# A change to a kernel

A Trainium2 kernel in raw Bass. Each change is traced through the code before it is run; then its result is given, and at the end why.

## The inputs

From the reference program:

~~~python
kernel_name = 'mk_audio_tower_d1_tok_audfeat768_r4_b19ad9'
~~~

The reference program's inputs, by name, type and shape:

~~~text
x: float32 [32, 125, 192]
L0_tok_w: float32 [192, 1]
L0_tok_b: float32 [1]
L0_attn_w_qkv: float32 [576, 192]
L0_attn_b_qkv: float32 [576]
L0_attn_w_proj: float32 [192, 192]
L0_attn_b_proj: float32 [192]
L0_attn_sw_qkv: float32 [576]
L0_attn_sw_proj: float32 [192]
L0_attn_s_a1: float32 [1]
L0_attn_s_attn: float32 [1]
L0_attn_s_a2: float32 [1]
L0_attn_s_a3: float32 [1]
L0_ffn_scale: float32 [192]
L0_ffn_gate_w: float32 [16, 192]
L0_ffn_gate_b: float32 [16]
L0_ffn_w1: float32 [16, 192, 384]
L0_ffn_b1: float32 [16, 384]
L0_ffn_w2: float32 [16, 192, 192]
L0_ffn_b2: float32 [16, 192]
~~~

## The kernel

This version passes the check below. Parts that the changes do not touch are left out, as marked.

~~~python
from contextlib import ExitStack
import numpy as np
import concourse.bass as bass
from concourse import mybir
ALU = mybir.AluOpType
ACT = mybir.ActivationFunctionType
AX = mybir.AxisListType.X
F32 = mybir.dt.float32
F16 = mybir.dt.float16
BF16 = mybir.dt.bfloat16
I8 = mybir.dt.int8
I16 = mybir.dt.int16
I32 = mybir.dt.int32
U16 = mybir.dt.uint16
B, N, C = 32, 125, 192
KEEP = 88
H, DH = 12, 16
E, FF = 16, 192
T = B * KEEP
TT = T // 128
NQ = B // 4
NT = 3 * NQ
MAIN = 96
TAIL = 32
HC = 3
CA, CB = 128, C - 128
XS = 16.0
WS = 64.0
LN_EPS = 1e-5
C0 = 0.35815147
TINY = 2.0 ** -60
# ... lines 32 to 34 left out
def audio_tower(nc, x, tok_w, tok_b, w_qkv, b_qkv, w_proj, b_proj, sw_qkv, sw_proj, s_a1, s_attn,
                s_a2, s_a3, ffn_scale, gate_w, gate_b, w1, b1, w2, b2, out):
    ctx = ExitStack()
    with ctx:
# ... lines 39 to 61 left out
        xT = carve([3, 4 * MAIN], F16, 2)
        qk8 = carve([6, 384], I8, 1)
# ... lines 64 to 66 left out
        vacc = carve([2, C], F32, 4)
# ... lines 68 to 74 left out
        fwT = sb("fwT", [MAIN, T], F16)
        gws = sb("gws", [128, 4, E], F16)
        stage = sb("stage", [128, 2, 1536], F32)
        S_u = sb("S_u", [128, H, KEEP], I8)
        S_w = sb("S_w", [128, H, KEEP], U16)
# ... lines 80 to 82 left out
        S_sq = sb("S_sq", [128, H, KEEP], F32)
        S_e = sb("S_e", [128, H, KEEP], F32)
# ... lines 85 to 90 left out
        pTs = sb("pTs", [128, H, 128], BF16)
# ... lines 92 to 99 left out
        idf = sb("idf", [128, 128], F32)
        idh = sb("idh", [128, 128], F16)
        idb = sb("idb", [128, 128], BF16)
        ones = sb("ones", [128, 128], F32)
        lower = sb("lower", [N, N], F32)
        iota = sb("iota", [N, MAIN], F32)
        score = sb("score", [N, B], F32)
        scoreb = sb("scoreb", [N, B], F32)
        rank = sb("rank", [N, B], F32)
        sc = sb("sc", [128, 8], F32)
        inv = sb("inv", [128, 4], F32)
        kf = sb("kf", [128, 24], F32)
        ki = sb("ki", [128, 4], I32)
        one_row = sb("one_row", [128, 1], F32)
        one_ws = sb("one_ws", [128, 1], F32)
        qkA = sb("qkA", [128, 6], F32)
        qkB = sb("qkB", [128, 6], F32)
        sw_n = sb("sw_n", [MAIN, 8], F32)
        isw_n = sb("isw_n", [MAIN, 8], F32)
        vA = sb("vA", [128, C], F32)
        vB = sb("vB", [128, C], F32)
        pA = sb("pA", [128, C], F32)
        pB = sb("pB", [128, C], F32)
# ... lines 123 to 125 left out
        mv2 = sb("mv2", [128, NT, 2], F32)
        rs = sb("rs", [128, 6, NT], F32)
        b2s = sb("b2s", [MAIN, C], F16)
# ... lines 129 to 138 stand in the diff
        pick = [buf[0:N, :, :].rearrange("p a b -> p (a b)").bitcast(F32)[:, 0:4 * MAIN].rearrange("p (b n) -> p b n", b=4)
                for buf in (S_pow, S_p)]
        used[0] = 0
# ... lines 142 to 145 left out
        aw = [carve([2, 2 * FF], F16, 2) for _ in range(2)]
        aT = [carve([2, 384], F16, 2) for _ in range(2)]
# ... lines 148 to 164 left out
        fwide = S_sq[:, :, :].rearrange("p a b -> p (a b)")[:, 0:TT * 48].bitcast(F16).rearrange("p (t r) -> p t r", t=TT)
        extra = sb("extra", [128, 3 * E + C], F32)
        stb = sb("stb", [128, NT, 6], F32)
        pS = pb("pS", [128, 4, 512], F32)
        pP = pb("pP", [128, 2, 1024], BF16)
        pO = pb("pO", [128, 512], F32)
        pX = pb("pX", [128, 512], F32)
        proj_ps = pP[:, 1, 512:896].bitcast(F32)
        s_all = pS[:, :, 0:HC * KEEP]
        u_all = S_u[:, :, :].rearrange("p (j c) m -> p j (c m)", j=4)
# ... lines 175 to 183 stand in the diff
        hid_ps = [pS[:, 0:2, 0:2 * FF], pS[:, 2:4, 0:2 * FF]]
        aT_ps = [b[:, 0:384].bitcast(F16).rearrange("p (e n) -> p e n", e=2) for b in (pX, pO)]
        sum_ps = [pP[:, i, :].bitcast(F32)[:, 0:C] for i in range(2)]
        names = """tok_loaded small_loaded pads_zeroed nat_loaded nat8 nat_wide zeroed wt_ps wt_done consts
            iota_ready masks_ready
            scored score_ready diag_ready bcast tied ranked picked gathered evac_x stat_a stat_b var1 root1 rstd1
            norm1 high1 low1 pool_steps xT_tail xr_filled xr_drained qk_cast v_8 v_cast
            scores_ready u_ready max_ready w_ready g_ready rho_ready pow_ready sq_ready e_ready
            sum_ready sum1_ready ln_ready y_ready ratio_ready rb_ready p_ready pT_ready pTs_ready o_ready
            o8_ready oq_ready proj_ready pr_a pr_b resid stats2
# ... lines 194 to 201 left out
        stage_loaded = [sem(f"stage_loaded{i}") for i in range(2)]
# ... lines 203 to 205 left out
        K_UQ, K_X, K_IX, K_GB, K_C, K_NB2, K_KK, K_CO, K_TINY, K_LNE = range(10)
        def k(col):
            return kf[:, col:col + 1]
# ... lines 209 to 310 left out
        def _(pool):
            pool.memset(qkA[:, :], 0.0).then_inc(s["pads_zeroed"], 1)
            pool.memset(qkB[:, :], 0.0).then_inc(s["pads_zeroed"], 1)
            pool.memset(extra[:, :], 0.0).then_inc(s["extra_zero"], 1)
            for t in (idf, idh, idb):
# ... lines 316 to 319 left out
            for t in (idf, idh, idb):
                pool.affine_select(out=t[:, :], in_=t[:, :], compare_op=ALU.not_equal, fill=1.0, base=0,
                                   pattern=[[-1, 128]], channel_multiplier=1).then_inc(s["masks_ready"], 1)
            pool.affine_select(out=lower[:, :], in_=lower[:, :], compare_op=ALU.is_gt, fill=0.0, base=0,
                               pattern=[[-1, N]], channel_multiplier=1).then_inc(s["masks_ready"], 1)
            pool.iota(iota[:, :], [[1, MAIN]], base=0, channel_multiplier=0,
# ... lines 326 to 338 stand in the diff
                                                    (gws[0:CB, 3, :], extra[0:CB, E:2 * E], gws[0:CB, 2, :]),
                                                    (gws[96:128, 3, :], extra[96:128, 2 * E:3 * E], gws[96:128, 3, :]),
                                                    (b2s[64:MAIN, :], extra[64:MAIN, 3 * E:], b2s[64:MAIN, :]))):
                    pool.wait_ge(s["extra_low"], done)
                    pool.tensor_tensor(dst, a, b, ALU.subtract).then_inc(s["extra_low"], 1)
            def low_expert(m, e, r, half):
                st, done = stage_in[r][:, half, :], m * 10 + 5 * half
                pool.wait_ge(s["stage_high"], m * 3 + 3)
                for k_, (rows, kind, ws, at, width) in enumerate(((slice(0, 128), 0, w1s, 0, 384), (slice(0, CB), 2, w1s, 384, 384),
                                                                  (slice(96, 128), 3, w1s, 1152, 384), (slice(0, 128), 0, w2s, 768, C),
                                                                  (slice(0, CB), 2, w2s, 960, C))):
                    if k_ or half:
# ... lines 351 to 370 stand in the diff
                low_halves(pool, xw, xn, s["low1"])
            def settled():
                pool.sem_inc(s["pool_steps"], 1)
            def cast_qk(q, r):
                for c in range(2 * HC):
                    pool.wait_ge(s["xr_drained"], 11 * q + (4 + c))
                    settled()
                    pool.tensor_copy((qT, kT)[c // HC][r][:, c % HC, :], qk8[:, c, :]).then_inc(s["qk_cast"], 1)
            def cast_v(q, r, h):
                pool.wait_ge(s["v_8"], 2 * q + (h + 1))
                settled()
                for b in range(2):
                    pool.tensor_copy(vq[r][:, 2 * h + b, :, 0:DH],
                                     v8[0:MAIN, 2 * h + b, :].rearrange("p (h d) -> p h d", d=DH)).then_inc(s["v_cast"], 1)
# ... lines 385 to 389 left out
            def slot(st, n, q):
                i, rn = st % 3, (st // 3 + 1) % 2
                if 2 <= st <= NT + 1:
                    pool.wait_ge(s["o8_ready"], n - 1)
                    if st >= 3:
# ... lines 395 to 411 stand in the diff
                    if i == 2:
                        cast_v(q + 1, rn, 0)
                        cast_v(q + 1, rn, 1)
                if i == 2 and st // 3 + 2 < NQ:
                    low_x(q + 2)
            tile_slots(pool, slot)
            for q in range(NQ):
# ... lines 419 to 422 left out
            pool.wait_ge(s["fw_high"], 2)
            pool.tensor_tensor(fwide[:, :, 32:32 + E], fw2[:, :, :], fwide[:, :, 0:E],
                               ALU.subtract).then_inc(s["fw_low"], 1)
# ... lines 426 to 441 stand in the diff
                               ACT.Copy).then_inc(s["stage_high"], 1)
                act.wait_ge(s["stage_scaled"], m + 1)
                act.activation(w2s[:, 0:4:2, bass.ds(e, 2), :].rearrange("p k e f -> p e k f"),
                               stage_in[r][:, :, 768:1152].rearrange("p e (k f) -> p e k f", k=2),
                               ACT.Copy).then_inc(s["stage_high"], 1)
            def high_w1(e, r):
# ... lines 448 to 478 stand in the diff
                act.activation(u_all, s_all, ACT.Identity, scale=k(K_UQ)).then_inc(s["u_ready"], 1)
# ... lines 480 to 486 stand in the diff
                i, nxt = st % 3, st // 3 + 1 < NQ
                if st < NT:
                    act.wait_ge(s["w_ready"], n + 1)
                    act.wait_ge(s["pow_ready"], n)
                    act.activation(S_g[:, :, :], S_w[:, :, :], ACT.Identity, scale=k(K_IX),
                                   bias=k(K_GB)).then_inc(s["g_ready"], 1)
                if nxt and i == 1:
                    quant_qk(q + 1, 0)
                if st < NT - 1:
                    quant_scores(n + 1)
                if nxt and i == 1:
                    quant_qk(q + 1, 1)
                if 2 <= st <= NT + 1:
                    act.wait_ge(s["o_ready"], n - 1)
# ... lines 501 to 510 stand in the diff
                        act.wait_ge(s["ratio_ready"], n)
                    act.activation(S_sq[:, :, :], S_rho[:, :, :], ACT.Square, bias=k(K_NB2)).then_inc(s["sq_ready"], 1)
                if nxt and i == 1:
                    quant_qk(q + 1, 2)
                if 1 <= st <= NT:
# ... lines 516 to 518 left out
                    act.activation(pTs[0:KEEP, 0:8, :].rearrange("p h n -> p (h n)"), pP[0:KEEP, 0, :],
                                   ACT.Copy).then_inc(s["pTs_ready"], 1)
                    act.wait_ge(s["pT_ready"], 2 * n)
                    act.activation(pTs[0:KEEP, 8:12, :].rearrange("p h n -> p (h n)"), pP[0:KEEP, 1, 0:512],
                                   ACT.Copy).then_inc(s["pTs_ready"], 1)
                if nxt and i == 1:
                    quant_qk(q + 1, 3)
                    quant_qk(q + 1, 4)
# ... lines 527 to 533 stand in the diff
                if nxt and i == 1:
                    quant_qk(q + 1, 5)
                if st < NT:
                    act.wait_ge(s["ln_ready"], n + 1)
                    act.activation(S_sq[:, :, :], S_sq[:, :, :], ACT.Exp, scale=-1.0).then_inc(s["y_ready"], 1)
# ... lines 539 to 543 left out
            for q in range(NQ):
# ... lines 545 to 547 left out
                act.activation(tw[:, :, 0:C], ts_[:, :, :], ACT.Copy).then_inc(s["high2"], 1)
# ... lines 549 to 552 left out
            for col in (0, 64):
                act.activation(fwide[:, :, col:col + E], fw2[:, :, :], ACT.Copy).then_inc(s["fw_high"], 1)
            for g in range(3):
                act.wait_ge(s["fwT_filled"], g + 1)
                m = min(8, TT - 8 * g)
                act.activation(fwT[:, 1024 * g:1024 * g + 128 * m], fwT_psum[g][:, 0:128 * m],
                               ACT.Copy).then_inc(s["fwT_ready"], 1)
            def pair(st, p, it):
# ... lines 561 to 571 left out
                if 2 <= st <= 8 * TT + 1:
# ... lines 573 to 575 left out
                    act.activation(aT[r], aT_ps[r], ACT.Copy).then_inc(s["aTs_ready"], 1)
            pair_slots(act, pair)
        @block.vector
        def _(dve):
            chain = [0]
            def link(ins):
                chain[0] += 1
                ins.then_inc(s["dve_chain"], 1)
                dve.wait_ge(s["dve_chain"], chain[0])
            dve.wait_ge(s["tok_loaded"], 16)
            for b in range(B):
# ... lines 587 to 590 left out
                dve.tensor_tensor_reduce(junk[b % 10], x_in[:, b, :], wtok[:, :], 1.0, 0.0, ALU.mult, ALU.add,
# ... lines 592 to 594 left out
            dve.tensor_scalar(scoreb[:, :], score[:, :], sc[0:N, 0:1], None, ALU.add).then_inc(s["score_ready"], 1)
            link(dve.reciprocal(inv[:, :], sc[:, 1:5]))
            link(dve.reciprocal(isw_n[:, :], sw_n[:, :]))
            dve.wait_ge(s["nat_loaded"], 32)
            for j in range(6):
# ... lines 600 to 641 stand in the diff
                    n = 3 * q + i
                    if n >= 3:
                        dve.wait_ge(s["stat_b"], n - 2)
                    dve.bn_stats(st6[:, i, :], xsel[:, n, :]).then_inc(s["stat_a"], 1)
                for i in range(3):
                    n = 3 * q + i
                    dve.wait_ge(s["stat_a"], n + 1)
                    dve.bn_aggr(mv[:, n, :], st6[:, i, :]).then_inc(s["stat_b"], 1)
            dve.wait_ge(s["masks_ready"], 5)
            for g in range(NQ):
                dve.wait_ge(s["bcast"], g + 1)
                for j in range(4):
                    b = 4 * g + j
                    if b >= 5:
                        dve.wait_ge(s["ranked"], b - 4)
                    dve.scalar_tensor_tensor(junk[b % 5][:, 0:N], bc_ps[g % 2][0:N, j, :], scoreb[:, b:b + 1],
                                             lower[:, :], ALU.is_equal, ALU.mult).then_inc(s["tied"], 1)
                for j in range(4):
                    b = 4 * g + j
                    dve.wait_ge(s["tied"], b + 1)
# ... lines 662 to 677 stand in the diff
            link(dve.reciprocal(rs[:, 2, :], rs[:, 1, :]))
            link(dve.tensor_scalar(rs[:, 3, :], rs[:, 2, :], XS, None, ALU.mult))
            def norm_x(q):
                for i in range(3):
                    if i == 0:
                        dve.wait_ge(s["low1"], 2 * q)
                    dve.tensor_scalar(xn[:, i, :], xsel[:, 3 * q + i, :], mv[:, 3 * q + i, 0:1],
                                      rs[:, 3, bass.ds(3 * q + i, 1)], ALU.subtract, ALU.mult).then_inc(s["norm1"], 1)
            def evac_xT(q, i):
# ... lines 687 to 696 stand in the diff
                if not first:
                    dve.wait_ge(s["v_cast"], 4 * q + (2 * h - 2))
                dve.tensor_tensor(v8[0:MAIN, 2 * h:2 * h + 2, :], vacc[0:MAIN],
                                  vB[0:MAIN, :].unsqueeze(1).broadcast_to([MAIN, 2, C]), ALU.add).then_inc(s["v_8"], 1)
            dve.wait_ge(s["gathered"], NQ)
            norm_x(0)
# ... lines 703 to 709 stand in the diff
                i, nxt = st % 3, st // 3 + 1 < NQ
                m = n - 3
                if st < NT:
# ... lines 713 to 718 left out
                    dve.scalar_tensor_tensor(S_w[:, :, :], S_u[:, :, :], k(K_C),
                                             negmx[:, :].unsqueeze(2).broadcast_to([128, H, KEEP]), ALU.add,
                                             ALU.add).then_inc(s["w_ready"], 1)
                if st >= 3:
                    dve.wait_ge(s["proj_ready"], n - 2)
                    dve.tensor_tensor(pr[:, :], proj_ps, pA[:, :], ALU.mult).then_inc(s["pr_a"], 1)
# ... lines 725 to 746 left out
                if st >= 3:
                    dve.wait_ge(s["pr_a"], n - 2)
                    dve.tensor_tensor(pr8[:, :], pr[:, :], pB[:, :], ALU.add).then_inc(s["pr_b"], 1)
                if st < NT:
                    dve.wait_ge(s["g_ready"], n + 1)
                    dve.wait_ge(s["sq_ready"], n)
                    dve.scalar_tensor_tensor(S_rho[:, :, :], S_g[:, :, :], k(K_X), S_w[:, :, :], ALU.mult,
                                             ALU.subtract).then_inc(s["rho_ready"], 1)
                    dve.wait_ge(s["e_ready"], n)
# ... lines 756 to 765 stand in the diff
                    dve.tensor_scalar(stg[:, :, 0:1152], stg[:, :, 0:1152], WS, None, ALU.mult).then_inc(s["stage_scaled"], 1)
                if nxt and i == 2:
                    quant_v(q + 1, 0, False)
                    scale_v(q + 1, 1)
                if st >= 3:
                    dve.wait_ge(s["pr_b"], n - 2)
                    dve.scalar_tensor_tensor(xsel[:, m, :], pr8[:, :], sc[:, 4:5], xsel[:, m, :], ALU.mult,
                                             ALU.add).then_inc(s["resid"], 1)
                if nxt and i == 2:
                    quant_v(q + 1, 1, False)
                if i == 2 and st // 3 + 2 < NQ:
# ... lines 777 to 780 left out
                if st < NT:
# ... lines 782 to 789 left out
                    dve.tensor_reduce(esum[:, :], S_e[:, :, :], AX, ALU.add).then_inc(s["sum_ready"], 1)
# ... lines 791 to 795 left out
            for n in range(NT):
                ins = dve.bn_aggr(mv2[:, n, :], stb[:, n, :])
# ... lines 798 to 851 left out
            for t in range(TT):
                ins = dve.max(best[:, t, :], gates[:, t, 0:E])
# ... lines 854 to 858 left out
            for t in range(TT):
                ins = dve.match_replace(out=marked[:, t, :], in_to_replace=keep4[:, t, :], in_values=gates[:, t, :],
# ... lines 861 to 879 left out
            def pair(st, p, it):
# ... lines 881 to 901 left out
                if st < 8 * TT:
                    if st >= 2:
                        dve.wait_ge(s["a_ready"], 2 * p - 2)
                    dve.tensor_scalar(lin[r], hid_ps[r][:, :, FF:2 * FF], -6.0 * XS * WS, 8.0 * XS * WS, ALU.max,
# ... lines 906 to 912 left out
            dve.wait_ge(s["fwT_ready"], 3)
            pair_slots(dve, pair)
            finish_tile(1, TT - 1, TT // 2 - 1)
# ... lines 916 to 932 stand in the diff
                    pe.wait_ge(s["evac_x"], g - 1)
                for i in range(3):
                    pe.matmul(xsel_ps[g % 2][0:MAIN, i, :], pick[g % 2][:, i, :], x_in[:, 4 * g + i, :],
                              start=True, stop=True)
# ... lines 937 to 943 stand in the diff
                    pe.wait_ge(s["ranked"], 4 * (g - 1))
# ... lines 945 to 953 stand in the diff
                pe.wait_ge(s["xr_drained"], 11 * q + i)
                src = xw[:, i, :]
# ... lines 956 to 974 stand in the diff
                pe.wait_ge(s["u_ready"], n)
                for c in range(HC):
                    for rows, at, m, b in ((slice(0, MAIN), MAIN * i, MAIN, i),
                                           (slice(MAIN, 128), 3 * MAIN + TAIL * i, TAIL, 3)):
                        for j in range(4):
                            blk = slice(32 * j, 32 * j + 32)
                            ins = pe.matmul(pS[rows, j, KEEP * c:KEEP * c + KEEP], qT[r][blk, c, at:at + m],
                                            kT[r][blk, c, MAIN * b:MAIN * b + KEEP], start=True, stop=True)
                ins.then_inc(s["scores_ready"], 1)
            pe.wait_ge(s["low1"], 2)
# ... lines 985 to 993 stand in the diff
                if nxt and i == 1:
                    project_qk(q + 1, 0)
                if nxt and i == 2:
                    project_v(q + 1, 0)
# ... lines 998 to 1000 left out
                if nxt and i == 0:
                    pe.wait_ge(s["low1"], 2 * (q + 1) + 2)
# ... lines 1003 to 1007 left out
                if 1 <= st <= NT:
# ... lines 1009 to 1011 left out
                    for h in range(8):
                        ins = pe.transpose(pP[0:KEEP, 0, 128 * h:128 * h + 128], S_p[:, h, :].bitcast(BF16), idb[:, :])
                    ins.then_inc(s["pT_ready"], 1)
                    if st >= 3:
                        pe.wait_ge(s["pr_a"], n - 2)
                    for h in range(8, 12):
                        ins = pe.transpose(pP[0:KEEP, 1, 128 * (h - 8):128 * (h - 8) + 128], S_p[:, h, :].bitcast(BF16),
# ... lines 1019 to 1026 left out
                if 2 <= st <= NT + 1:
# ... lines 1028 to 1031 left out
                    for c in range(HC):
                        ins = pe.matmul(proj_ps, oq[:, 128 * c:128 * c + 128], WpT[:, c, :],
                                        start=c == 0, stop=c == HC - 1)
                    ins.then_inc(s["proj_ready"], 1)
                if 1 <= st <= NT:
# ... lines 1037 to 1042 left out
                    for c in range(HC):
                        for j in range(4):
                            for b, lo, hi in ((ip, 0, MAIN), (3, MAIN, 128)):
                                ins = pe.matmul(pO[32 * j:32 * j + 32, 128 * c + lo:128 * c + hi],
# ... lines 1047 to 1055 left out
            for q in range(NQ):
                pe.wait_ge(s["low2"], 2 * q + 2)
                for i in range(3):
# ... lines 1059 to 1061 left out
                    src, dst = tw[:, i, :], tT_ps[n % 2]
# ... lines 1063 to 1069 left out
            for t in range(TT):
                cols = slice(128 * t, 128 * t + 128)
                for n, (lhs, kind) in enumerate(((tT[:, 0, cols], 0), (tT[:, 0, cols], 1), (tT[:, 1, cols], 0),
                                                 (tT[:, 2, cols], 2), (tE[:, cols], 3))):
                    ins = pe.matmul(gate_psum[:, t, :], lhs, gws[:, kind, :], start=n == 0, stop=n == 4)
            ins.then_inc(s["gate_filled"], 1)
            pe.wait_ge(s["fw_low"], 1)
            for t in range(TT):
                ins = pe.transpose(fwT_psum[t // 8][:, 128 * (t % 8):128 * (t % 8) + 128], fwide[:, t, :], idh[:, :])
# ... lines 1079 to 1082 left out
            def pair(st, p, it):
                r = st % 2
                if st < 8 * TT:
# ... lines 1086 to 1089 left out
                    for e in range(2):
                        ee = 2 * (st % 8) + e
                        for n, (lhs, kind) in enumerate(((tT[:, 0, bass.ts(t, 128)], 0), (tT[:, 0, bass.ts(t, 128)], 1),
                                                         (tT[:, 1, bass.ts(t, 128)], 0), (tT[:, 2, bass.ts(t, 128)], 2),
                                                         (tE[:, bass.ts(t, 128)], 3))):
                            ins = pe.matmul(hid_ps[r][:, e, :], lhs, w1s[:, kind, ee, :], start=n == 0, stop=n == 4)
                    ins.then_inc(s["h_ready"], 1)
                if 2 <= st <= 8 * TT + 1:
# ... lines 1098 to 1101 left out
                    for e in range(2):
                        src = aw[r][:, e, :]
                        dst = aT_ps[r][:, e, :].rearrange("p (k n) -> p k n", k=3)
                        pe.transpose(dst[:, 0, :], src[:, 0:CA], idh[:, :])
                        pe.transpose(dst[:, 1, :], src[:, 256:384], idh[:, :])
                        ins = pe.transpose(dst[:, 2, :], src[:, CA:CA + 128], idh[:, :])
                    ins.then_inc(s["aT_filled"], 1)
                if st >= 3:
# ... lines 1110 to 1116 left out
                    for e in range(2):
                        ee = 2 * (pst % 8) + e
                        src = aT[1 - r][:, e, :].rearrange("p (k n) -> p k n", k=3)
                        last = pst % 8 == 7 and e == 1
                        for n, (lhs, kind, rows) in enumerate(((0, 0, 128), (0, 1, 128), (1, 0, 128), (2, 2, 128),
                                                               (2, 3, CB))):
                            ins = pe.matmul(sum_ps[tpar], src[0:rows, lhs, :], w2s[0:rows, kind, ee, :], start=False,
# ... lines 1124 to 1148 left out
~~~

## The check

Each version is built for the chip and then run in the instruction-level simulator with its race detector on. The run must end, and the outputs must be finite and agree with the reference within bounds. A version can fail by a data race, a semaphore race, a deadlock, NaN or inf, wrong values, a read of memory that it has not written, or a refusal by the build. The simulator fills memory that was never written with NaN and refuses most reads of bytes that still belong to an earlier tile.

## Change 1, to the kernel above

~~~diff
--- before.py
+++ after.py
@@ -129,10 +129,10 @@
         stage_in = [stage, tT[:, :, :].rearrange("p a b -> p (a b)").bitcast(F32)[:, 0:3072].rearrange("p (e x) -> p e x", e=2)]
         w_nat = tE[0:MAIN, :].bitcast(F32)[:, 0:6 * C].rearrange("p (j c) -> p j c", j=6)
         wp_nat = fwT[:, :].bitcast(F32)[:, 0:2 * C].rearrange("p (j c) -> p j c", j=2)
-        w_i8 = S_sq[0:MAIN, :, :].rearrange("p a b -> p (a b)")[:, 0:6 * C // 4].bitcast(I8).rearrange("p (j c) -> p j c", j=6)
-        wp_i8 = S_sq[0:MAIN, :, :].rearrange("p a b -> p (a b)")[:, 300:300 + 2 * C // 4].bitcast(I8).rearrange("p (j c) -> p j c", j=2)
-        w_wide = S_e[0:MAIN, :, :].rearrange("p a b -> p (a b)")[:, 0:6 * 128].bitcast(F16).rearrange("p (j c) -> p j c", j=6)
-        wp_wide = pTs[0:MAIN, :, :].rearrange("p a b -> p (a b)")[:, 0:768].rearrange("p (j h d) -> p j h d", j=2, h=H)
+        w_i8 = fwT[:, :].bitcast(I8)[:, 1536:1536 + 6 * C].rearrange("p (j c) -> p j c", j=6)
+        wp_i8 = fwT[:, :].bitcast(I8)[:, 2688:2688 + 2 * C].rearrange("p (j c) -> p j c", j=2)
+        w_wide = pTs[0:MAIN, :, :].rearrange("p a b -> p (a b)").bitcast(F16).rearrange("p (j c) -> p j c", j=6)
+        wp_wide = S_w[0:MAIN, :, :].rearrange("p a b -> p (a b)").bitcast(BF16)[:, 0:768].rearrange("p (j h d) -> p j h d", j=2, h=H)
         junk = [buf[0:N, :, :].rearrange("p a b -> p (a b)")[:, C * i:C * i + C] for buf in (S_sq, S_e) for i in range(5)]
         diag = [buf[0:N, :, :].rearrange("p a b -> p (a b)").bitcast(F32)[:, 0:4 * N].rearrange("p (b n) -> p b n", b=4)
                 for buf in (S_g, S_rho, S_rb, S_ratio)]
@@ -175,9 +175,11 @@
         xsel_ps = [pS[:, 2 * i:2 * i + 2, :].rearrange("p b (t c) -> p (b t) c", t=2)[:, 0:3, 0:C] for i in range(2)]
         bc_ps = [pO[:, 0:4 * N].rearrange("p (b n) -> p b n", b=4), pX[:, 0:4 * N].rearrange("p (b n) -> p b n", b=4)]
         wT_ps = [pP[:, i, :].bitcast(F16) for i in range(2)]
-        wpT_ps = pO[:, :].bitcast(BF16)[:, 0:HC * C].rearrange("p (c n) -> p c n", c=HC)
+        wpT_ps = pS[:, 3, :].bitcast(BF16)[:, 0:HC * C].rearrange("p (c n) -> p c n", c=HC)
         xT_ps = pX[:, 0:C].bitcast(F16).rearrange("p (k n) -> p k n", k=3)
         v_ps = pX[0:MAIN, 0:2 * C].rearrange("p (b c) -> p b c", b=2)
+        first_ps = [pX] + [pS[:, j, :] for j in range(4)] + [pO]
+        v_first = [bank[0:MAIN, 0:2 * C].rearrange("p (b c) -> p b c", b=2) for bank in (pX, pS[:, 0, :])]
         tT_ps = [b[:, 0:C].bitcast(F16).rearrange("p (k n) -> p k n", k=3) for b in (pX, pO)]
         gate_psum = pP[:, 0, :].bitcast(F32)[:, 0:TT * E].rearrange("p (t e) -> p t e", t=TT)
         fwT_psum = [pS[:, i, :].bitcast(F16)[0:MAIN, :] for i in range(3)]
@@ -326,13 +328,6 @@
                       allow_small_or_imprecise_dtypes=True).then_inc(s["masks_ready"], 1)
             for t in (WA, WD, stage[:, :, 1152:1536], stage_in[1][:, :, 1152:1536], vq[0], vq[1], wp_wide):
                 pool.memset(t[tuple([slice(None)] * len(t.shape))], 0.0).then_inc(s["zeroed"], 1)
-            pool.wait_ge(s["zeroed"], 7)
-            pool.wait_ge(s["nat8"], 8)
-            pool.tensor_copy(w_wide[:, :, 0:C], w_i8).then_inc(s["nat_wide"], 1)
-            pool.tensor_copy(w_wide[:, :, C:256], w_i8[:, :, CA:C]).then_inc(s["nat_wide"], 1)
-            for j in range(2):
-                pool.tensor_copy(wp_wide[:, j, :, 0:DH],
-                                 wp_i8[:, j, :].rearrange("p (h d) -> p h d", d=DH)).then_inc(s["nat_wide"], 1)
             def low_extra():
                 pool.wait_ge(s["extra_high"], 4)
                 for done, (dst, a, b) in enumerate(((gws[:, 1, :], extra[:, 0:E], gws[:, 0, :]),
@@ -351,20 +346,33 @@
                         pool.wait_ge(s["stage_low"], done + k_)
                     pool.tensor_tensor(ws[rows, min(kind + 1, 3), e, :], st[rows, at:at + width],
                                        ws[rows, kind, e, :], ALU.subtract).then_inc(s["stage_low"], 1)
+            def pick_tokens(g):
+                if g >= 2:
+                    pool.wait_ge(s["gathered"], g - 1)
+                for j in range(4):
+                    b = 4 * g + j
+                    pool.wait_ge(s["ranked"], b + 1)
+                    pool.tensor_scalar(pick[g % 2][:, j, :], iota[:, :], rank[:, b:b + 1], None,
+                                       ALU.is_equal).then_inc(s["picked"], 1)
+            pool.wait_ge(s["zeroed"], 7)
+            pool.wait_ge(s["masks_ready"], 5)
             pool.wait_ge(s["score_ready"], 1)
-            for g in range(NQ):
-                if g >= 4:
-                    pool.wait_ge(s["bcast"], g - 3)
-                pool.tensor_tensor(diag[g % 4], idf[0:N, 0:N].unsqueeze(1).broadcast_to([N, 4, N]),
-                                   scoreb[:, 4 * g:4 * g + 4].unsqueeze(2).broadcast_to([N, 4, N]),
-                                   ALU.mult).then_inc(s["diag_ready"], 1)
-                if g == 3:
+            for g in range(NQ + 3):
+                if g < NQ:
+                    if g >= 4:
+                        pool.wait_ge(s["bcast"], g - 3)
+                    pool.tensor_tensor(diag[g % 4], idf[0:N, 0:N].unsqueeze(1).broadcast_to([N, 4, N]),
+                                       scoreb[:, 4 * g:4 * g + 4].unsqueeze(2).broadcast_to([N, 4, N]),
+                                       ALU.mult).then_inc(s["diag_ready"], 1)
+                if g >= 3:
+                    pick_tokens(g - 3)
+                if g == 4:
                     low_extra()
                     pool.wait_ge(s["extra_low"], 4)
-                if g >= 4:
-                    low_expert((g - 4) // 2, g - 4, (g - 4) // 2 % 2, g % 2)
-            for e in range(4, 8):
-                low_expert(e // 2, e, e // 2 % 2, e % 2)
+                if g >= 5 and g % 2:
+                    e = (g - 5) // 2
+                    low_expert(e // 2, e, e // 2, e % 2)
+            low_expert(1, 3, 1, 1)
             def low_x(q):
                 pool.wait_ge(s["norm1"], 3 * q + 3)
                 pool.wait_ge(s["high1"], q + 1)
@@ -395,17 +403,17 @@
                         pool.wait_ge(s["proj_ready"], n - 2)
                     settled()
                     pool.tensor_copy(oq[:, :], o8[:, :]).then_inc(s["oq_ready"], 1)
-                if st == 0:
+                if st == 21:
                     pool.wait_ge(s["nat8"], 8)
-                    pool.wait_ge(s["low1"], 4)
+                    pool.wait_ge(s["oq_ready"], n - 1)
                     pool.memset(tE[64:128, :], 0.0).then_inc(s["te_ones"], 1)
                     for m, p in enumerate((64, 96)):
                         pool.wait_ge(s["te_ones"], m + 1)
                         pool.memset(tE[p:p + 1, :], XS).then_inc(s["te_ones"], 1)
                     pool.wait_ge(s["te_ones"], 3)
-                if i == 0 and 3 <= st <= 12:
+                if i == 0 and st <= 15:
                     for half in range(2):
-                        low_expert(q + 3, q * 2 + (6 + half), (st // 3 + 3) % 2, half)
+                        low_expert(q + 2, q * 2 + (4 + half), st // 3 % 2, half)
                 if st // 3 + 1 < NQ:
                     if i == 1:
                         cast_qk(q + 1, rn)
@@ -426,16 +434,23 @@
         @block.scalar
         def _(act):
             act.wait_ge(s["zeroed"], 7)
+            act.wait_ge(s["nat8"], 8)
+            act.activation(w_wide[:, :, 0:C], w_i8, ACT.Copy).then_inc(s["nat_wide"], 1)
+            act.activation(w_wide[:, :, C:256], w_i8[:, :, CA:C], ACT.Copy).then_inc(s["nat_wide"], 1)
+            for j in range(2):
+                act.activation(wp_wide[:, j, :, 0:DH], wp_i8[:, j, :].rearrange("p (h d) -> p h d", d=DH),
+                               ACT.Copy).then_inc(s["nat_wide"], 1)
             act.wait_ge(s["wt_ps"], 3)
             for dst, src in ((WA, wT_ps[0]), (WD, wT_ps[1])):
                 act.activation(dst[:, 0:768].rearrange("p (g d) -> p g d", d=32)[:, :, 0:DH],
                                src[:, 0:2 * C].rearrange("p (g d) -> p g d", d=DH), ACT.Copy).then_inc(s["wt_done"], 1)
                 act.activation(dst[:, 768:768 + C], src[:, 2 * C:3 * C], ACT.Copy).then_inc(s["wt_done"], 1)
             act.activation(WpT[:, :, :], wpT_ps, ACT.Copy).then_inc(s["wt_done"], 1)
-            act.wait_ge(s["extra_scaled"], 1)
-            for dst, src in ((gws[:, 0, :], extra[:, 0:E]), (gws[:, 2, :], extra[:, E:2 * E]),
-                             (gws[64:128, 3, :], extra[64:128, 2 * E:3 * E]), (b2s[:, :], extra[0:MAIN, 3 * E:])):
-                act.activation(dst, src, ACT.Copy).then_inc(s["extra_high"], 1)
+            def high_extra():
+                act.wait_ge(s["extra_scaled"], 1)
+                for dst, src in ((gws[:, 0, :], extra[:, 0:E]), (gws[:, 2, :], extra[:, E:2 * E]),
+                                 (gws[64:128, 3, :], extra[64:128, 2 * E:3 * E]), (b2s[:, :], extra[0:MAIN, 3 * E:])):
+                    act.activation(dst, src, ACT.Copy).then_inc(s["extra_high"], 1)
             def high_bias(m, e, r):
                 act.wait_ge(s["bias_scaled"], m + 1)
                 act.activation(w1s[64:128, 3, bass.ds(e, 2), :], stage_in[r][64:128, :, 1152:1536],
@@ -448,31 +463,33 @@
                 act.activation(w1s[:, 0:4:2, bass.ds(e, 2), :].rearrange("p k e f -> p e k f"),
                                stage_in[r][:, :, 0:768].rearrange("p e (k f) -> p e k f", k=2),
                                ACT.Copy).then_inc(s["stage_high"], 1)
-            act.wait_ge(s["consts"], 1)
             for q in range(NQ):
                 act.wait_ge(s["gathered"], q + 1)
                 act.activation(xsel[:, 3 * q:3 * q + 3, :], xsel_ps[q % 2], ACT.Copy).then_inc(s["evac_x"], 1)
-                if q % 2 == 0:
-                    m, r = q // 2, q // 2 % 2
-                    st = stage_in[r]
-                    act.wait_ge(stage_loaded[r], 128 * (m // 2 + 1))
+                if q == 0:
+                    high_extra()
+                if q in (1, 4):
+                    m = q // 3
+                    st = stage_in[m]
+                    act.wait_ge(s["consts"], 1)
+                    act.wait_ge(stage_loaded[m], 128)
                     act.activation(st[64:128, :, 1152:1344], st[64:128, :, 1152:1344], ACT.Copy, scale=WS)
                     act.activation(st[64:128, :, 1344:1536], st[64:128, :, 1344:1536], ACT.Identity, scale=WS,
                                    bias=one_ws[64:128, :]).then_inc(s["bias_scaled"], 1)
                     act.activation(st[:, :, 0:1152], st[:, :, 0:1152], ACT.Copy, scale=WS).then_inc(s["stage_scaled"], 1)
-                    high_bias(m, q, r)
-                else:
-                    high_w1(q - 1, q // 2 % 2)
+                if q in (2, 5):
+                    high_bias(q // 3, 2 * (q // 3), q // 3)
+                    high_w1(2 * (q // 3), q // 3)
             act.wait_ge(s["var1"], 1)
             act.activation(rs[:, 1, :], rs[:, 0, :], ACT.Sqrt).then_inc(s["root1"], 1)
             def high_x(q):
                 act.wait_ge(s["norm1"], 3 * q + 3)
                 act.activation(xw[:, :, 0:C], xn[:, :, :], ACT.Copy).then_inc(s["high1"], 1)
-            def quant_qk(q, c):
+            def quant_qk(q, c, bank=pX):
                 act.wait_ge(s["xr_filled"], 11 * q + (4 + c))
                 if c == 0:
                     act.wait_ge(s["qk_cast"], 6 * q)
-                act.activation(qk8[:, c, :], pX[:, 0:384], ACT.Identity, scale=qkA[:, c:c + 1],
+                act.activation(qk8[:, c, :], bank[:, 0:384], ACT.Identity, scale=qkA[:, c:c + 1],
                                bias=qkB[:, c:c + 1]).then_inc(s["xr_drained"], 1)
             def quant_scores(n):
                 act.wait_ge(s["scores_ready"], n + 1)
@@ -480,7 +497,7 @@
             act.wait_ge(s["consts"], 1)
             high_x(0)
             for c in range(6):
-                quant_qk(0, c)
+                quant_qk(0, c, first_ps[c])
             high_x(1)
             quant_scores(0)
             def slot(st, n, q):
@@ -501,10 +518,9 @@
                     if st >= 3:
                         act.wait_ge(s["oq_ready"], n - 2)
                     act.activation(o8[:, :], pO[:, 0:384], ACT.Identity, scale=k(K_CO)).then_inc(s["o8_ready"], 1)
-                late = i == 0 and 3 <= st <= 12
+                late, r = i == 0 and st <= 15, st // 3 % 2
                 if late:
-                    r = (st // 3 + 3) % 2
-                    high_bias(q + 3, q * 2 + 6, r)
+                    high_bias(q + 2, q * 2 + 4, r)
                 if st < NT:
                     act.wait_ge(s["rho_ready"], n + 1)
                     if st >= 1:
@@ -527,7 +543,7 @@
                 if i == 2 and st // 3 + 2 < NQ:
                     high_x(q + 2)
                 if late:
-                    high_w1(q * 2 + 6, r)
+                    high_w1(q * 2 + 4, r)
                 if st < NT:
                     act.wait_ge(s["e_ready"], n + 1)
                     act.activation(S_sq[:, :, :], S_e[:, :, :], ACT.Ln, bias=k(K_TINY)).then_inc(s["ln_ready"], 1)
@@ -600,42 +616,43 @@
                 dve.tensor_scalar(w_i8[:, j, :], w_nat[:, j, :], isw_n[:, j:j + 1], None, ALU.mult).then_inc(s["nat8"], 1)
             for j in range(2):
                 dve.tensor_scalar(wp_i8[:, j, :], wp_nat[:, j, :], isw_n[:, 6 + j:7 + j], None, ALU.mult).then_inc(s["nat8"], 1)
-            t0, t1, t2 = kf[:, 10:13], kf[:, 13:16], kf[:, 16:19]
-            ia = inv[:, 1:2]
-            link(dve.tensor_scalar(kf[:, 10:11], ia, 0.6931, None, ALU.mult))
-            link(dve.tensor_scalar(kf[:, 11:12], ia, 0.96963238 / C0, None, ALU.mult))
-            link(dve.tensor_scalar(kf[:, 12:13], ia, ia, 1.0 / C0, ALU.mult, ALU.mult) if False else
-                 dve.scalar_tensor_tensor(kf[:, 12:13], ia, 1.0 / C0, ia, ALU.mult, ALU.mult))
-            link(dve.tensor_copy(ki[:, 0:3], t0))
-            link(dve.tensor_copy(t1, ki[:, 0:3]))
-            link(dve.tensor_tensor(t2, t1, t0, ALU.is_gt))
-            link(dve.tensor_tensor(t1, t1, t2, ALU.subtract))
-            link(dve.tensor_tensor(kf[:, 16:17], kf[:, 13:14], kf[:, 10:11], ALU.is_lt))
-            link(dve.tensor_tensor(k(K_X), kf[:, 13:14], kf[:, 16:17], ALU.add))
-            link(dve.reciprocal(k(K_IX), k(K_X)))
-            link(dve.tensor_scalar(k(K_GB), k(K_IX), -0.5, 0.5, ALU.mult, ALU.add))
-            link(dve.tensor_scalar(k(K_C), k(K_X), 30.0, None, ALU.mult))
-            link(dve.tensor_scalar(k(K_NB2), kf[:, 14:15], -0.5, None, ALU.mult))
-            link(dve.tensor_tensor(kf[:, 17:18], k(K_NB2), k(K_NB2), ALU.mult))
-            link(dve.tensor_tensor(k(K_KK), kf[:, 15:16], kf[:, 17:18], ALU.subtract))
-            link(dve.scalar_tensor_tensor(kf[:, 18:19], sc[:, 1:2], DH ** -0.5, sc[:, 1:2], ALU.mult, ALU.mult))
-            link(dve.tensor_tensor(k(K_UQ), kf[:, 18:19], ia, ALU.mult))
-            link(dve.tensor_scalar(kf[:, 19:20], sc[:, 1:2], 2.0 ** 111, None, ALU.mult))
-            link(dve.tensor_tensor(k(K_CO), kf[:, 19:20], inv[:, 2:3], ALU.mult))
-            link(dve.memset(k(K_TINY), TINY))
-            link(dve.memset(one_row[:, :], 0.0))
-            for p in (64, 96):
-                link(dve.memset(one_row[p:p + 1, :], 1.0))
-            link(dve.tensor_scalar(one_ws[:, :], one_row[:, :], WS, None, ALU.mult))
-            link(dve.tensor_scalar(qkA[:, :], qkA[:, :], inv[:, 0:1], 1.0 / XS, ALU.mult, ALU.mult))
-            link(dve.tensor_scalar(qkB[:, :], qkB[:, :], inv[:, 0:1], None, ALU.mult))
-            link(dve.tensor_scalar(vA[:, :], vA[:, :], inv[:, 0:1], 1.0 / XS, ALU.mult, ALU.mult))
-            link(dve.tensor_scalar(vB[:, :], vB[:, :], inv[:, 0:1], None, ALU.mult))
-            link(dve.tensor_scalar(pA[:, :], pA[:, :], sc[:, 3:4], inv[:, 3:4], ALU.mult, ALU.mult))
-            link(dve.tensor_scalar(pB[:, :], pB[:, :], inv[:, 3:4], None, ALU.mult))
-            dve.wait_ge(s["extra_loaded"], 16 * 8)
-            dve.tensor_scalar(extra[:, :], extra[:, :], WS, None, ALU.mult).then_inc(s["extra_scaled"], 1)
-            dve.engine_nop().then_inc(s["consts"], 1) if False else dve.memset(kf[:, 20:21], 0.0).then_inc(s["consts"], 1)
+            def constants():
+                t0, t1, t2 = kf[:, 10:13], kf[:, 13:16], kf[:, 16:19]
+                ia = inv[:, 1:2]
+                link(dve.tensor_scalar(kf[:, 10:11], ia, 0.6931, None, ALU.mult))
+                link(dve.tensor_scalar(kf[:, 11:12], ia, 0.96963238 / C0, None, ALU.mult))
+                link(dve.tensor_scalar(kf[:, 12:13], ia, ia, 1.0 / C0, ALU.mult, ALU.mult) if False else
+                     dve.scalar_tensor_tensor(kf[:, 12:13], ia, 1.0 / C0, ia, ALU.mult, ALU.mult))
+                link(dve.tensor_copy(ki[:, 0:3], t0))
+                link(dve.tensor_copy(t1, ki[:, 0:3]))
+                link(dve.tensor_tensor(t2, t1, t0, ALU.is_gt))
+                link(dve.tensor_tensor(t1, t1, t2, ALU.subtract))
+                link(dve.tensor_tensor(kf[:, 16:17], kf[:, 13:14], kf[:, 10:11], ALU.is_lt))
+                link(dve.tensor_tensor(k(K_X), kf[:, 13:14], kf[:, 16:17], ALU.add))
+                link(dve.reciprocal(k(K_IX), k(K_X)))
+                link(dve.tensor_scalar(k(K_GB), k(K_IX), -0.5, 0.5, ALU.mult, ALU.add))
+                link(dve.tensor_scalar(k(K_C), k(K_X), 30.0, None, ALU.mult))
+                link(dve.tensor_scalar(k(K_NB2), kf[:, 14:15], -0.5, None, ALU.mult))
+                link(dve.tensor_tensor(kf[:, 17:18], k(K_NB2), k(K_NB2), ALU.mult))
+                link(dve.tensor_tensor(k(K_KK), kf[:, 15:16], kf[:, 17:18], ALU.subtract))
+                link(dve.scalar_tensor_tensor(kf[:, 18:19], sc[:, 1:2], DH ** -0.5, sc[:, 1:2], ALU.mult, ALU.mult))
+                link(dve.tensor_tensor(k(K_UQ), kf[:, 18:19], ia, ALU.mult))
+                link(dve.tensor_scalar(kf[:, 19:20], sc[:, 1:2], 2.0 ** 111, None, ALU.mult))
+                link(dve.tensor_tensor(k(K_CO), kf[:, 19:20], inv[:, 2:3], ALU.mult))
+                link(dve.memset(k(K_TINY), TINY))
+                link(dve.memset(one_row[:, :], 0.0))
+                for p in (64, 96):
+                    link(dve.memset(one_row[p:p + 1, :], 1.0))
+                link(dve.tensor_scalar(one_ws[:, :], one_row[:, :], WS, None, ALU.mult))
+                link(dve.tensor_scalar(qkA[:, :], qkA[:, :], inv[:, 0:1], 1.0 / XS, ALU.mult, ALU.mult))
+                link(dve.tensor_scalar(qkB[:, :], qkB[:, :], inv[:, 0:1], None, ALU.mult))
+                link(dve.tensor_scalar(vA[:, :], vA[:, :], inv[:, 0:1], 1.0 / XS, ALU.mult, ALU.mult))
+                link(dve.tensor_scalar(vB[:, :], vB[:, :], inv[:, 0:1], None, ALU.mult))
+                link(dve.tensor_scalar(pA[:, :], pA[:, :], sc[:, 3:4], inv[:, 3:4], ALU.mult, ALU.mult))
+                link(dve.tensor_scalar(pB[:, :], pB[:, :], inv[:, 3:4], None, ALU.mult))
+                dve.wait_ge(s["extra_loaded"], 16 * 8)
+                dve.tensor_scalar(extra[:, :], extra[:, :], WS, None, ALU.mult).then_inc(s["extra_scaled"], 1)
+                dve.memset(kf[:, 20:21], 0.0).then_inc(s["consts"], 1)
             def stats_x(q):
                 dve.wait_ge(s["evac_x"], q + 1)
                 for i in range(3):
@@ -662,16 +679,12 @@
                     dve.scalar_tensor_tensor(junk[5 + b % 5][:, 0:N], bc_ps[g % 2][0:N, j, :], scoreb[:, b:b + 1],
                                              junk[b % 5][:, 0:N], ALU.is_gt, ALU.add,
                                              accum_out=rank[:, b:b + 1]).then_inc(s["ranked"], 1)
-                if g >= 2:
-                    dve.wait_ge(s["gathered"], g - 1)
-                for j in range(4):
-                    b = 4 * g + j
-                    dve.wait_ge(s["ranked"], b + 1)
-                    dve.tensor_scalar(pick[g % 2][:, j, :], iota[:, :], rank[:, b:b + 1], None,
-                                      ALU.is_equal).then_inc(s["picked"], 1)
-                if g >= 1:
-                    stats_x(g - 1)
-            stats_x(NQ - 1)
+                if g == 1:
+                    constants()
+                if g >= 4:
+                    stats_x(g - 4)
+            for q in range(NQ - 4, NQ):
+                stats_x(q)
             dve.wait_ge(s["stat_b"], NT)
             dve.tensor_scalar(rs[:, 0, :], mv[:, :, 1], LN_EPS, None, ALU.add).then_inc(s["var1"], 1)
             dve.wait_ge(s["root1"], 1)
@@ -687,10 +700,10 @@
                 dve.wait_ge(s["xr_filled"], 11 * q + (i + 1))
                 dve.tensor_copy(xT[:, :, 3 * MAIN + TAIL * i:3 * MAIN + TAIL * (i + 1)], xT_ps[:, :, MAIN:128]).then_inc(s["xT_tail"], 1)
                 dve.tensor_copy(xT[:, :, MAIN * i:MAIN * i + MAIN], xT_ps[:, :, 0:MAIN]).then_inc(s["xr_drained"], 1)
-            def scale_v(q, h):
+            def scale_v(q, h, bank=v_ps):
                 dve.wait_ge(s["xr_filled"], 11 * q + (10 + h))
                 dve.wait_ge(s["v_8"], 2 * q + h)
-                dve.tensor_tensor(vacc[0:MAIN], v_ps, vA[0:MAIN, :].unsqueeze(1).broadcast_to([MAIN, 2, C]),
+                dve.tensor_tensor(vacc[0:MAIN], bank, vA[0:MAIN, :].unsqueeze(1).broadcast_to([MAIN, 2, C]),
                                   ALU.mult).then_inc(s["xr_drained"], 1)
             def quant_v(q, h, first):
                 dve.wait_ge(s["xr_drained"], 11 * q + (10 + h))
@@ -703,7 +716,7 @@
             for i in range(3):
                 evac_xT(0, i)
             for h in range(2):
-                scale_v(0, h)
+                scale_v(0, h, v_first[h])
                 quant_v(0, h, True)
             norm_x(1)
             def slot(st, n, q):
@@ -756,10 +769,10 @@
                     dve.tensor_scalar(S_pow[:, :, :], S_g[:, :, :], 127.0, 128.0, ALU.add, ALU.mult).then_inc(s["pow_ready"], 1)
                 if nxt and i == 0:
                     evac_xT(q + 1, 2)
-                if i == 0 and 3 <= st <= 12:
-                    r = (st // 3 + 3) % 2
+                if i == 0 and st <= 15:
+                    r = st // 3 % 2
                     stg = stage_in[r]
-                    dve.wait_ge(stage_loaded[r], q * 64 + 64 * (5 - r))
+                    dve.wait_ge(stage_loaded[r], q * 64 + 64 * (4 - r))
                     dve.tensor_scalar(stg[64:128, :, 1152:1344], stg[64:128, :, 1152:1344], WS, None, ALU.mult)
                     dve.tensor_scalar(stg[64:128, :, 1344:1536], stg[64:128, :, 1344:1536], one_row[64:128, :], WS,
                                       ALU.add, ALU.mult).then_inc(s["bias_scaled"], 1)
@@ -916,17 +929,6 @@
         @block.tensor
         def _(pe):
             pe.wait_ge(s["masks_ready"], 5)
-            pe.wait_ge(s["nat_wide"], 4)
-            for kind in range(2):
-                for j in range(6):
-                    ins = pe.transpose(wT_ps[kind][:, MAIN * j:MAIN * j + MAIN],
-                                       w_wide[:, j, 128 * kind:128 * kind + 128], idh[0:MAIN, 0:MAIN])
-                ins.then_inc(s["wt_ps"], 1)
-            for c in range(HC):
-                for j in range(2):
-                    ins = pe.transpose(wpT_ps[:, c, MAIN * j:MAIN * j + MAIN],
-                                       wp_wide[:, j, 4 * c:4 * c + 4, :].rearrange("p h d -> p (h d)"), idb[0:MAIN, 0:MAIN])
-            ins.then_inc(s["wt_ps"], 1)
             def gather(g):
                 pe.wait_ge(s["picked"], 4 * g + 4)
                 if g >= 2:
@@ -937,7 +939,6 @@
                     ins = pe.matmul(xsel_ps[g % 2][MAIN:128, i, :], pick[g % 2][:, 3, TAIL * i:TAIL * i + TAIL],
                                     x_in[:, 4 * g + 3, :], start=True, stop=True)
                 ins.then_inc(s["gathered"], 1)
-            pe.wait_ge(s["wt_done"], 5)
             for g in range(NQ):
                 pe.wait_ge(s["diag_ready"], g + 1)
                 if g >= 2:
@@ -945,9 +946,24 @@
                 pe.matmul((pO, pX)[g % 2][:, 0:4 * N],
                           ones[0:N, :], diag[g % 4].rearrange("p b n -> p (b n)"),
                           start=True, stop=True).then_inc(s["bcast"], 1)
-                if g >= 1:
-                    gather(g - 1)
-            gather(NQ - 1)
+                if g == 1:
+                    pe.wait_ge(s["nat_wide"], 4)
+                    for kind in range(2):
+                        for j in range(6):
+                            ins = pe.transpose(wT_ps[kind][:, MAIN * j:MAIN * j + MAIN],
+                                               w_wide[:, j, 128 * kind:128 * kind + 128], idh[0:MAIN, 0:MAIN])
+                        ins.then_inc(s["wt_ps"], 1)
+                    for c in range(HC):
+                        for j in range(2):
+                            ins = pe.transpose(wpT_ps[:, c, MAIN * j:MAIN * j + MAIN],
+                                               wp_wide[:, j, 4 * c:4 * c + 4, :].rearrange("p h d -> p (h d)"), idb[0:MAIN, 0:MAIN])
+                    ins.then_inc(s["wt_ps"], 1)
+                if g >= 3:
+                    if g == 4:
+                        pe.wait_ge(s["wt_done"], 5)
+                    gather(g - 3)
+            for g in range(NQ - 3, NQ):
+                gather(g)
             pe.wait_ge(s["evac_x"], NQ)
             pe.wait_ge(s["ranked"], B)
             def transpose_x(q, i):
@@ -956,19 +972,19 @@
                 pe.transpose(xT_ps[:, 0, :], src[:, 0:CA], idh[:, :])
                 pe.transpose(xT_ps[:, 1, :], src[:, 256:384], idh[:, :])
                 pe.transpose(xT_ps[:, 2, :], src[:, CA:CA + 128], idh[:, :]).then_inc(s["xr_filled"], 1)
-            def project_qk(q, c):
-                pe.wait_ge(s["xr_drained"], 11 * q + (3 + c))
+            def project_qk(q, c, bank=pX):
+                pe.wait_ge(s["xr_drained"], 11 * q + (3 + c) if bank is pX else 3)
                 pe.wait_ge(s["xT_tail"], 3 * q + 3)
                 for kind, W in enumerate((WA, WA, WD)):
-                    ins = pe.matmul(pX[:, 0:384], W[:, 128 * c:128 * c + 128], xT[:, kind, :],
+                    ins = pe.matmul(bank[:, 0:384], W[:, 128 * c:128 * c + 128], xT[:, kind, :],
                                     start=kind == 0, stop=kind == 2)
                 ins.then_inc(s["xr_filled"], 1)
-            def project_v(q, h):
-                pe.wait_ge(s["xr_drained"], 11 * q + (9 + h))
+            def project_v(q, h, bank=v_ps):
+                pe.wait_ge(s["xr_drained"], 11 * q + (9 + h) if bank is v_ps else 9)
                 for b in range(2):
                     i = 2 * h + b
                     for kind, W in enumerate((WA, WA, WD)):
-                        ins = pe.matmul(v_ps[:, b, :], xT[:, kind, MAIN * i:MAIN * i + MAIN], W[:, 768:768 + C], start=kind == 0, stop=kind == 2)
+                        ins = pe.matmul(bank[:, b, :], xT[:, kind, MAIN * i:MAIN * i + MAIN], W[:, 768:768 + C], start=kind == 0, stop=kind == 2)
                 ins.then_inc(s["xr_filled"], 1)
             def scores(n, Q, i, r):
                 pe.wait_ge(s["qk_cast"], 6 * Q + 6)
@@ -985,9 +1001,11 @@
             for i in range(3):
                 transpose_x(0, i)
             for c in range(6):
-                project_qk(0, c)
-            for h in range(2):
-                project_v(0, h)
+                project_qk(0, c, first_ps[c])
+            pe.wait_ge(s["xr_drained"], 9)
+            project_v(0, 0, v_first[0])
+            project_v(0, 1, v_first[1])
+            pe.wait_ge(s["xr_drained"], 11)
             scores(0, 0, 0, 0)
             def slot(st, n, q):
                 i, nxt = st % 3, st // 3 + 1 < NQ
~~~

### Trace

1. Hunks in order.
 - Views: `w_i8`, `wp_i8` go to fwT, `w_wide` to pTs, `wp_wide` to S_w, `wpT_ps` to pS bank 3. New `first_ps` and `v_first`.
 - Pool: int8 widening leaves, `pick_tokens` arrives, diag loop runs to NQ+3, experts 0..3 stay in the prologue. tE memsets move to st 21, late experts cover st 0..15.
 - ACT: widening arrives, `high_extra` deferred, stage work at q 1, 2, 4, 5, `bank` argument.
 - DVE: `constants()` runs at g==1, pick removed, `stats_x` lags by 4, new `stage_loaded` count.
 - PE: weight transposes at g==1, gather lags by 3, first projections spread over banks.

2. Sizes. fwT has T=2816 F16, 5632 bytes per partition. `wp_nat` takes bytes 0..1536, `w_i8` 1536..2688, `wp_i8` 2688..3072: disjoint. pTs has 1536 elements = 6*256 for `w_wide`. S_w has 12*88=1056 elements and `wp_wide` needs 768 = 2*12*32. `wpT_ps` is 576 bf16, 1152 bytes, inside one 2 KiB bank.

3. Is `wp_wide` zeroed before ACT fills it? It is the seventh memset, and ACT has `act.wait_ge(s["zeroed"], 7)` and then `nat8` 8. Every column of `w_wide` is written: 0..192, then 192..256. The two ranges are disjoint. ACT reads int8 from SBUF and writes SBUF, which is legal. PE waits `nat_wide` 4.

4. Can S_w or pTs be overwritten early? DVE first writes S_w in slot 0, after `gathered` NQ. Gather(1) lies behind `wt_done` 5, which follows `wt_ps` 3. ACT writes pTs from slot 1 on. Ordered.

5. PSUM in the prologue. wpT sits in bank 3. `xsel_ps[0]` is banks 0,1, so gather(0) at g=3 does not touch it while ACT may be reading. `xsel_ps[1]` is banks 2,3, and gather(1) at g=4 comes after `pe.wait_ge(s["wt_done"], 5)`. The ACT reader is finished there. bcast uses pO/pX, and bcast g waits `ranked` 4*(g-1), so all readers of group g-2 are done.

6. Deadlock question over the four engines.
 - Pool g=0..2 makes three diags. At g=3 it makes diag 4, and pick_tokens(0) needs `ranked` 4, from DVE g=0, from bcast 1. PE reaches g=1, bcasts, then waits `nat_wide` 4, which depends on DVE's earlier `nat8` and Pool's earlier `zeroed`.
 - DVE g=1 ranks 8, then `constants()` waits on DMA. ACT finishes `wt_done`, evacuates q=0 after gather(0), then `high_extra` waits `extra_scaled` from that DVE g=1 call. No cycle.
 - Pool g=4: `bcast` 1, pick(1), low_extra waits `extra_high` 4, which ACT gives after q=0.
 - Pool g=5: diag 6, pick(2) (`gathered` 1, `ranked` 12), then low_expert waits `stage_high` 3, given by ACT at q=2 after `gathered` 3. gather(2) needs `picked` 12 and diag 6, both issued before low_expert. Closed.
 - Pool g=9: low_expert(1,2,1,0) waits `stage_high` 6, ACT q=5, `gathered` 6, `picked` 24, done at g=8. Closed.
 - Last: pick(7) at g=10 waits `gathered` 6 and `ranked` 32. DVE g=7 needs bcast 8 and `stats_x` up to evac 4. It completes.

7. Pick on Pool. `iota` is Pool's own output. The Trainium skill's GPSIMD page warns that consecutive Pool instructions are no barrier; `pool.wait_ge(s["masks_ready"], 5)` is present, and also covers idf. rank comes through `ranked` b+1. Reuse of pick[g%2] waits `gathered` g-1. Operands are in SBUF.

8. The removed DVE pick carried `ranked` waits. Do the junk buffers lose an order? Write b of junk[5+b%5] follows write b-5. The tied step of b waits `ranked` b-4, which covers b-5. junk[b%5] has the same wait. Closed. The scores' first use of junk ends before this by lines left out; the weight views no longer share those buffers.

9. `constants()` at g=1: its steps are linked, and `consts` follows them. ACT waits `consts` before `one_ws` at q=1. Extra has its own semaphore.

10. Experts. ACT q=1,2 gives m=0 and q=4,5 gives m=1. Pool does e=0,1,2 and then 3. Late: q=0..5 gives m=2..7, r = m%2. `stage_loaded`: q=0,r=0: 256; q=1,r=1: 64+192=256; q=2: 128+256=384; q=5,r=1: 320+192=512. Loads number 2,2,3,4 of 128 each: correct. Increment counts per m stay 3 high and 10 low, so the sync block's unseen reload waits should still be met.

11. Slot 0 late order. ACT does g, quant_scores(1), then high_bias waits `bias_scaled` 3. DVE reaches it after rho and pow, whose `sq_ready` and `e_ready` counts are 0. Reload of stage 0 needs m=0's `stage_low`, done in the prologue. ACT high_w1 follows and Pool's low_expert gets `stage_high` 9. In slot 0, no printed line makes ACT or DVE need Pool past that point.

12. `tile_slots` is left out and may fold slots into a runtime loop. The passing late range 3..12 and the low_x limit at st 18 only allow folding inside 3..14. There the new rule is uniform too. Slots 0, 15 and 21 then stand alone.

13. tE at st 21: the copy to oq in slot st is number st-1, so `oq_ready` n-1=20 is met by Pool's own just-issued copy. w_nat readers are done by `nat8` 8. The memsets are chained by te_ones. Stage 1 uses tT, not tE.

14. First projections. PE has waited `evac_x` NQ and `ranked` B, so pS, pO and pX are free. first_ps[0] is pX, so it waits 3; the others also wait 3. ACT waits `xr_filled` 4+c, one bank each, so reader and writer are in different banks.

15. Could `xr_drained` 9 be met by mixed increments? It needs evac 3 plus six quants. scale_v(0,0) increments only after `xr_filled` 10, which PE makes after its wait at 9. quant_v waits 10, then 11. v_first[1] is pS bank 0, whose qk reader (c=1) is done by 9. Later calls take default `v_ps` and `pX`, so the identity tests hold and the old counts apply.

16. scores(0) writes pS 0..3 after `pe.wait_ge(s["xr_drained"], 11)`: every qk read and the v read of bank 0 are finished. transpose_x(1,0) writes pX at 11 as well. Closed.

17. Weighing. No fault stands in the printed lines. The riskiest new access is the projection into pS banks that v and scores reuse, closed by the waits at 9 and 11. Residual risk lies in the omitted sync block, `tile_slots` and the te_ones consumer. The forecast is a pass.

Verdict before the run: it passes the check (chance of passing: 85 in 100).

### Result

The version passed the check.

## Why change 1 passed

A near version failed with a semaphore race:

~~~text
SemaphoreRace: DVE (I-2665) increments semaphore 132:xr_drained from 9 to 10 and is not ordered after Pool (I-447)'s wait for it >= 6, which can be met by Activation (I-1229) (incremented it to 6) and also by this update: on hardware the wait may pass after either.
~~~

From that version to this one:

~~~diff
--- before.py
+++ after.py
@@ -981,5 +981,5 @@
                 ins.then_inc(s["xr_filled"], 1)
             def project_v(q, h, bank=v_ps):
-                pe.wait_ge(s["xr_drained"], 11 * q + (9 + h) if bank is v_ps else 5)
+                pe.wait_ge(s["xr_drained"], 11 * q + (9 + h) if bank is v_ps else 9)
                 for b in range(2):
                     i = 2 * h + b
@@ -1003,5 +1003,5 @@
             for c in range(6):
                 project_qk(0, c, first_ps[c])
-            pe.wait_ge(s["xr_drained"], 4)
+            pe.wait_ge(s["xr_drained"], 9)
             project_v(0, 0, v_first[0])
             project_v(0, 1, v_first[1])
~~~

The tightest place is the first trip, where `project_v(0, h, v_first[h])` no longer follows the per-bank chain of drains. `xr_drained` has two incrementers: DVE (`evac_xT`, `scale_v`) and ACT (`quant_qk`). Pool's `cast_qk(0, 0)` waits for 4 to 9, each meant for one ACT drain.

This version has `pe.wait_ge(s["xr_drained"], 9)` before the call, and `else 9` inside `project_v`. The three evacuations and all six ACT drains therefore precede `xr_filled` 10, which `scale_v` needs before it increments. The two updates of `scale_v` can only be the tenth and eleventh, and every Pool threshold is already met by ACT. Either of the two waits alone would give this order (not run).

The near version had 4 and 5 there. For the banks that was enough: pX is drained at 4, bank 0 at 5. But `scale_v` could then increment while ACT's later drains were pending, and Pool's wait for >= 6, that of c=2, could be met by DVE instead of ACT. The message names exactly this: DVE's update from 9 to 10 against Pool's wait. On a chip Pool could then read `qk8[:, 2, :]` before ACT wrote it (not run).

The rule, that an increment which a wait did not count must be ordered after that wait or after the increments that it counted, fits the message.

The trace in hindsight. Step 15 decided it: 9 "needs evac 3 plus six quants", and `scale_v` increments only after `xr_filled` 10. It applied this to PE's wait at 9 and did not list Pool's waits 4 to 9, though the same order closes them. Step 8 rested partly on left-out lines, step 10 on the unseen sync block, step 12 on a guess about `tile_slots`. The pass settles, for the checker, the doubts step 17 left about the sync block, `tile_slots` and the `te_ones` consumer.

To carry over. When projections are spread over banks and a wait on a semaphore shared by two engines is lowered, check every threshold above the lowered value that a third engine waits for, as well as whether the bank is free.
